# A change to a kernel

A Trainium2 kernel in Tile. Each change is traced through the code before it is run; then its result is given, and at the end why.

## The inputs

From the reference program:

~~~python
kernel_name = 'mk_adj_preln_d4_adj_256_188fe4'
~~~

The reference program's inputs, by name, type and shape:

~~~text
x: float32 [4096, 256]
adj: float32 [4096, 4096]
L0_gnn_W1: float32 [64, 256]
L0_gnn_W2: float32 [64, 64]
L0_gnn_W3: float32 [64, 256]
L0_gnn_U1: float32 [2, 256, 256]
L0_gnn_U2: float32 [2, 256, 256]
L0_gnn_ln_g: float32 [256]
L0_gnn_ln_b: float32 [256]
L1_gnn_W: float32 [256, 256]
L1_gnn_b: float32 [256]
L2_gnn_W: float32 [256, 256]
L2_gnn_a_l: float32 [4, 64]
L2_gnn_a_r: float32 [4, 64]
L3_gnn_weights: float32 [256, 256]
~~~

## The kernel

This version passes the check below. Parts that the changes do not touch are left out, as marked.

~~~python
from contextlib import ExitStack
from itertools import chain, islice
import concourse.bass as bass
import concourse.tile as tile
from concourse import mybir
from concourse._compat import with_exitstack
from concourse.masks import make_identity
F32 = mybir.dt.float32
BF16 = mybir.dt.bfloat16
I32 = mybir.dt.int32
U32 = mybir.dt.uint32
U8 = mybir.dt.uint8
# ... lines 13 to 19 left out
P = 128
N = 4096
D = 256
NB = N // P
DC = D // P
DA = 64
HEADS = 4
# ... lines 27 to 38 left out
CHUNKS = 5
# ... lines 40 to 61 left out
):
    nc = tc.nc
    const = ctx.enter_context(tc.tile_pool(name="const", bufs=1))
# ... lines 65 to 82 left out
    rdeg = const.tile([P, NB], F32, name="rdeg")
# ... lines 84 to 104 left out
    def transposed(pool, psum, src, tag, bufs=None):
# ... lines 106 to 111 left out
    CA = 8
# ... lines 113 to 119 left out
    def adj_product(acc, parts, v, own=None):
        for c in range(NB):
            nc.tensor.matmul(
# ... lines 123 to 126 left out
                stop=(c == NB - 1 and own is None),
            )
        if own is not None:
            nc.tensor.matmul(acc, ident, own, start=False, stop=True)
    def layer0_step(n, vf, va):
        with ExitStack() as st:
# ... lines 133 to 135 left out
            sm = st.enter_context(tc.tile_pool(name=f"sm{n}", bufs=4))
            wk = st.enter_context(tc.tile_pool(name=f"wk{n}", bufs=2))
            one = st.enter_context(tc.tile_pool(name=f"one{n}", bufs=1))
            ps = st.enter_context(tc.tile_pool(name=f"ps{n}", bufs=2, space=PSUM))
            ps1 = st.enter_context(tc.tile_pool(name=f"ps1{n}", bufs=1, space=PSUM))
# ... lines 141 to 168 left out
            def diffuse(b):
                width = vf.shape[2]
                acc = ps1.tile([P, width], F32, name="pr")
                adj_product(acc, load_adj(adj_pool, b), vf, own=vf[:, b, :])
                if n == 0:
                    nc.vector.reciprocal(rdeg[:, b : b + 1], acc[:, D : D + 1])
                xf = wk.tile([P, D], F32, name="xf")
                nc.scalar.mul(xf, acc[:, :D], rdeg[:, b : b + 1])
                return xf
            junk = one.tile([P, N], U8, name="junk")
            def last_kept(es, zs):
                rows = range(len(es))
                thr, t, s, w, u, steps = [], [], [], [], [], []
                for r in rows:
# ... lines 183 to 194 left out
                for h in (8, 4, 2, 1, 0):
                    for r in rows:
                        held(r)
                    up, down = (2.0**h, 2.0**-h) if h else (1.0, 0.5)
                    for r in rows:
                        nc.vector.tensor_scalar(w[r], s[r], thr[r], up - down, op0=ALU.is_ge, op1=ALU.mult)
                    for r in rows:
# ... lines 202 to 204 left out
                for r in rows:
                    nc.vector.tensor_scalar(steps[r], halves, u[r], None, op0=ALU.mult)
                    nc.vector.tensor_scalar_mul(t[r], u[r], 1.5)
                for k in range(MANTISSA):
                    for r in rows:
                        held(r)
                    for r in rows:
# ... lines 212 to 215 left out
                    for r in rows:
# ... lines 217 to 220 left out
            def keep(e, z, t, thr):
# ... lines 222 to 236 left out
                ra = sm.tile([P, 1], F32, name="ra")
                nc.vector.scalar_tensor_tensor(ra, z, 1e-12, total, op0=ALU.mult, op1=ALU.max)
                nc.vector.reciprocal(ra, ra)
                return ra
            def attend(a, ra):
                acc = ps1.tile([P, D], F32, name="pa")
# ... lines 243 to 253 left out
                nc.scalar.mul(xa, acc, ra)
                return xa
            def close(b, xf, xa):
                xb = one.tile([P, D], F32, name="xb")
                nc.sync.dma_start(xb, x[b * P : (b + 1) * P, :])
# ... lines 259 to 271 left out
                norm_relu(h[:, 0, :], xb, mean0, scale0, b)
# ... lines 273 to 282 left out
                nc.gpsimd.tensor_add(y, y, xb)
# ... lines 284 to 290 left out
            for g in range(NB // PAIR):
# ... lines 292 to 296 left out
                for r in range(PAIR):
                    b = PAIR * g + r
                    ra = keep(es[r], zs[r], ts[r], thrs[r])
                    xa = attend(es[r], ra)
# ... lines 301 to 313 left out
    with tc.tile_pool(name="h0", bufs=1) as hp:
        h0 = hp.tile([P, NB, D + 1], F32, name="h0")
        nc.vector.memset(h0[:, :, D : D + 1], 1.0)
        with tc.tile_pool(name="x0", bufs=1) as xp, tc.tile_pool(name="x0s", bufs=4) as xs:
# ... lines 318 to 325 left out
    with tc.tile_pool(name="v1", bufs=1) as vp:
# ... lines 327 to 351 left out
    def convolution(name, w_d, own, finish, bias_d=None):
        with ExitStack() as st:
            vp = st.enter_context(tc.tile_pool(name=f"{name}v", bufs=1))
            adj_pool = st.enter_context(tc.tile_pool(name=f"{name}adj", bufs=12))
            sm = st.enter_context(tc.tile_pool(name=f"{name}sm", bufs=4))
# ... lines 357 to 362 left out
            for b in range(NB):
                acc = ps.tile([P, D], F32, name="acc")
                adj_product(acc, load_adj(adj_pool, b), v, own=v[:, b, :] if own else None)
                finish(wk, b, acc, bias)
    def finish1(wk, b, acc, bias):
        y = wk.tile([P, D], F32, name="y")
        nc.vector.scalar_tensor_tensor(
            y, acc, rdeg[:, b : b + 1], bias, op0=ALU.mult, op1=ALU.add
# ... lines 371 to 376 left out
    CG = 4
    with ExitStack() as st:
        vp = st.enter_context(tc.tile_pool(name="gatv", bufs=1))
        sm = st.enter_context(tc.tile_pool(name="gatsm", bufs=4))
# ... lines 381 to 383 left out
        one = st.enter_context(tc.tile_pool(name="gatone", bufs=1))
        ps = st.enter_context(tc.tile_pool(name="gatps", bufs=2, space=PSUM))
        ps1 = st.enter_context(tc.tile_pool(name="gatps1", bufs=1, space=PSUM))
# ... lines 387 to 403 left out
        for rg in range(N // R):
            b0 = rg * RB
            masks = []
            for g in range(NB // CG):
# ... lines 408 to 410 left out
                for r in range(RB):
                    if g * CG <= b0 + r < (g + 1) * CG:
                        own = at[:, r, b0 + r - g * CG, :]
                        nc.vector.tensor_add(own, own, ident)
# ... lines 415 to 426 left out
            for c in range(NB):
                m = masks[c // CG][:, c % CG, :]
                for h in range(HEADS):
                    by = sr[:, c, h : h + 1]
                    if c == 0:
                        nc.vector.tensor_scalar(most[:, h, :], m, by, None, op0=ALU.add)
                    else:
                        nc.vector.scalar_tensor_tensor(
                            most[:, h, :], m, by, most[:, h, :], op0=ALU.add, op1=ALU.max
# ... lines 436 to 450 left out
            rows = []
            for name, src in (("steep_all", steep), ("flat_all", flat)):
# ... lines 453 to 462 left out
                rows.append(t)
            steep_all, flat_all = rows
# ... lines 465 to 530 left out
):
    nc = tc.nc
    const = ctx.enter_context(tc.tile_pool(name="const", bufs=1))
# ... lines 534 to 566 left out
    rdeg = const.tile([P, NB], F32, name="rdeg")
# ... lines 568 to 572 left out
    near_d, heads_d, base_d, summed_d = (
        dram.tile([N, D], F32, name=f"{name}_d") for name in ("near", "heads", "base", "summed")
# ... lines 575 to 577 left out
    CA = NB // QUARTERS
# ... lines 579 to 585 left out
    def listed_columns(marks, room, ps):
        flat = marks.rearrange("p l q b -> p (l q b)")
        for q in range(QUARTERS):
            own = q * (NB + CA)
            nc.vector.memset(flat[:, own : own + (P + 1) * (CA - 1) + 1 : P + 1], 0.0)
        keys, ramp = room[:, : CA * P], room[:, CA * P : 2 * CA * P]
        nc.gpsimd.iota(
            ramp.rearrange("p (l i) -> p l i", i=P),
            pattern=[[P, CA], [1, P]],
            base=1,
# ... lines 596 to 635 left out
        first = some([1])
        for q in range(QUARTERS):
            nc.vector.memset(first[q * 32 : (q + 1) * 32], q * float(N // QUARTERS))
# ... lines 639 to 641 left out
        nc.vector.tensor_scalar(at, at, first, None, op0=ALU.add)
# ... lines 643 to 652 left out
        nc.vector.scalar_tensor_tensor(at, at, float(NB), chunk, op0=ALU.mult, op1=ALU.add)
        base = some([CHUNKS, NB])
        nc.gpsimd.iota(
            base,
            pattern=[[0, CHUNKS], [N, NB]],
            base=0,
# ... lines 659 to 661 left out
        nc.vector.tensor_add(at, at, base)
        nc.vector.tensor_copy(adj_row, at)
    def gather(out, rows, index):
        nc.gpsimd.indirect_dma_start(
            out, None, rows, bass.IndirectOffsetOnAxis(ap=index, axis=0)
# ... lines 667 to 673 left out
    def sparse_product(acc, ac, v, own):
        for k in range(CHUNKS + 1):
            nc.tensor.matmul(
                acc, ac[:, k, :], v[:, k, :], start=(k == 0), stop=(k == CHUNKS and not own)
            )
        if own:
# ... lines 680 to 683 left out
    sm = layer0.enter_context(tc.tile_pool(name="sm", bufs=4))
    wk = layer0.enter_context(tc.tile_pool(name="wk", bufs=2))
    ps = layer0.enter_context(tc.tile_pool(name="ps", bufs=2, space=PSUM))
    ps1 = layer0.enter_context(tc.tile_pool(name="ps1", bufs=1, space=PSUM))
# ... lines 688 to 739 left out
    def beside(line, *others):
        for _ in line:
            for other in others:
                next(other, None)
# ... lines 744 to 759 left out
    def guess(n, pm):
# ... lines 761 to 767 left out
        pst = ps1.tile([P, NB, 2], F32, name="pst", tag="pa")
# ... lines 769 to 773 left out
                    py = ps.tile([P, 512], F32, name="py", tag="pmisc")
# ... lines 775 to 799 left out
            for _ in range(2):
                nc.vector.tensor_mul(t, y, y)
                nc.vector.scalar_tensor_tensor(t, t, -0.5, v, op0=ALU.mult, op1=ALU.mult)
                nc.vector.scalar_tensor_tensor(y, t, 1.5, y, op0=ALU.add, op1=ALU.mult)
            nc.vector.tensor_mul(y, y, v)
            nc.vector.scalar_tensor_tensor(v, y, -1.2816, v, op0=ALU.mult, op1=ALU.add)
            nc.vector.scalar_tensor_tensor(v, y, 3.5, v, op0=ALU.mult, op1=ALU.min)
            nc.vector.scalar_tensor_tensor(minus_guesses[n][:, bs], mu, -1.0, v, op0=ALU.mult, op1=ALU.subtract)
            yield
    def front(h0, kt, xs):
        pw = ps.tile([P, 4, P], F32, name="pw", tag="pmisc")
        for k in range(DC):
            nc.tensor.transpose(pw[:DA, k, :], w1[:, k, :], ident)
        w1_t = xs.tile([DA, DC, P], F32, name="w1_t")
        nc.scalar.copy(w1_t, pw[:DA, :DC, :])
        for k in range(DC):
            nc.tensor.matmul(
                pw[:, 2 + k, :], w1_t[:, k, :], w22.rearrange("p r m -> p (r m)"), start=True, stop=True
            )
        nc.scalar.copy(wq, pw[:, 2:, :])
        pm = ps1.tile([P, 512], F32, name="pm", tag="pr")
        spread_, scale, shift = (xs.tile([P, NB, k], F32, name=f"x_{k}{i}") for i, k in enumerate((2, 1, 1)))
        turned, pls = {}, {}
        LAG = 6
        def relu(b):
            if b % 4 == 0:
                group = slice(b, b + 4)
                nc.vector.scalar_tensor_tensor(
                    shift[:, group, 0], spread_[:, group, 0], -1.0, scale[:, group, 0], op0=ALU.mult, op1=ALU.mult
                )
            nc.scalar.activation(
                h0[:, b, :], x0[b // 16][:, b % 16, :], AF.Relu, bias=shift[:, b, :], scale=scale[:, b, :]
            )
        for i in range(NB + LAG + 4):
            o = i - LAG
            if i < NB:
                six = sm.tile([P, 6], F32, name="six")
                nc.vector.bn_stats(six, x0[i // 16][:, i % 16, :])
                nc.vector.bn_aggr(spread_[:, i, :], six)
                if i % 4 == 3:
                    group = slice(i - 3, i + 1)
                    var = sm.tile([P, 4], F32, name="var4")
                    nc.vector.tensor_scalar_add(var, spread_[:, group, 1], LN_EPS)
                    nc.gpsimd.tensor_tensor(scale[:, group, 0], var, minus_half[:, :4], op=ALU.pow)
            if 0 <= o + 1 < NB:
                relu(o + 1)
            if 0 <= o < NB:
                if o % 2 == 0:
                    pls[o // 2] = ps.tile([P, 2, 512], F32, name="pl")
                pt = pls[o // 2][:, o % 2, :256].rearrange("p (k i) -> p k i", k=DC)
                for k in range(DC):
                    nc.tensor.transpose(pt[:, k, :], h0[:, o, k * P : (k + 1) * P], ident)
                turned[o] = xs.tile([P, DC, P], F32, name="vt", bufs=3)
                nc.scalar.copy(turned[o], pt)
            if 0 <= o - 1 < NB:
                b = o - 1
                pkq = pls[b // 2][:, b % 2, 256:].rearrange("p (k i) -> p k i", k=2)
                keys(pkq, turned[b])
                half, place = key_place(b)
                nc.vector.tensor_copy(kt[half, place], pkq[half, 0, :])
                nc.vector.tensor_copy(near[:, b * P : (b + 1) * P], pkq[:, 1, :])
                if b % 4 == 3:
                    cols = slice((b - 3) * P, (b + 1) * P)
                    nc.sync.dma_start(q_d[0][:, cols], near[:, cols])
            if 0 <= o - 2 < NB and (o - 2) % 8 == 7:
                by_node(kt, (o - 2) // 8)
            if 0 <= o - 3 < NB and (o - 3) % 8 == 7:
                add_moments((o - 3) // 8, pm)
        guesses = guess(0, pm)
        next(guesses)
        return guesses
    ORDERS = (
        """
    opened below attend2@-1 s1@2 some_maxima flip4@-1 r1@2 flip5@-1 attend3@-1 take4@-1 take5@-1 flip6@-1
    second attend4@-1 take6@-1 attend5@-1 mark s2@2 mark maxima fill flip7@-1 attend6@-1 take7@-1 r2@2 attend7@-1
    order logits0@3 attended@-1 mark turn_pe@-1 third fill turn@-1 exps0@3 keys_pe@-1 logits1@3 cut
    keys@-1 exps1@3 xa_pe@-1 s0@3 mark r0@3 drop copy_xa@-1 s3@2 store_xa@-1 flip0 mark flip1 mark
    take0 h_pe@-1 take1 first r3@2 flip2 attend0 mark mark attend1 store_h@-1 take2 flip3 take3 fill
    """,
        """
    below second_short take4@-1 maxima opened s2@2 attend3@-1 attend4@-1 take5@-1 spread1@-1 r2@2 attend5@-1
    flip6@-1 flip7@-1 fill order logits0@3 take6@-1 normalised@-3 attend6@-1 exps0@3 third fill logits1@3 take7@-1
    exps1@3 stood@-3 cut mix0 s0@3 laid@-3 s3@2 projected@-3 finish@-1 level@-2 mixed0 drop mix1 tabled@-3
    r0@3 r3@2 attend7@-1 shifted@-2 first flip0 spread0 flip1 take0 heads@-1 s1@3 attend0 take1 r1@3 flip2 flip3
    take2 attend1 take3 flip4 attend2 flip5 fill
    """,
    )
    def layer0_step(n, va, kt, own, extra=None):
        end, minus_guess = ends[n], minus_guesses[n]
        state = [{} for _ in range(NB)]
        def small(name, width=1, bufs=None):
            return sm.tile([P, width], F32, name=name, bufs=bufs)
        def logits(b, half):
            s = state[b]
            if half == 0:
                s["sums"] = small("sums", 4)
                s["qb"] = wk.tile([P, P], F32, name="qb")
                nc.sync.dma_start(s["qb"], q_d[n][:, b * P : (b + 1) * P])
            s["pl"] = []
            for j in (2 * half, 2 * half + 1):
                pl = ps.tile([P, 2, 512], F32, name="pl")
                for r in range(2):
                    rows = slice(r * DA, (r + 1) * DA)
                    nc.tensor.matmul(
                        pl[:, r, :],
                        s["qb"][rows],
                        kt[rows, j * 512 : (j + 1) * 512],
                        start=True,
                        stop=True,
                    )
                s["pl"].append((j, pl))
        def exponentials(b):
            s = state[b]
            if "e" not in s:
                s["e"] = e_pool.tile([P, N], F32, name="e")
            for j, pl in s["pl"]:
                nc.scalar.activation(
                    s["e"][:, j * 1024 : (j + 1) * 1024],
                    pl.rearrange("p r c -> p (r c)"),
                    AF.Exp,
                    bias=minus_guess[:, b : b + 1],
                    accum_out=s["sums"][:, j : j + 1],
                )
        def evaluate(b, k, funcs=(AF.Sign, AF.Relu)):
            s = state[b]
            width = PART if k < 2 else N
            if AF.Sign in funcs:
                s["signs"], s["gap"] = small("signs"), small("gap")
                s.setdefault("at", ones)
            for func in funcs:
                nc.scalar.activation(
                    unread[:, :width],
                    s["e"][:, :width],
                    func,
                    bias=s["at"],
                    scale=-1.0,
                    accum_out=s["signs"] if func == AF.Sign else s["gap"],
                )
        def aim(b):
            skip = small("skip", 4)
            nc.vector.scalar_tensor_tensor(
                skip,
                state[b]["sums"],
                (1.0 - TOP_P) * PART / N,
                fours,
                op0=ALU.mult,
                op1=ALU.mult,
                accum_out=end["goal"][:, b : b + 1],
            )
            yield
        def measured(b, k):
            s = state[b]
            width, goal = (PART, end["goal"][:, b : b + 1]) if k < 2 else (N, s["full_goal"])
            pair = s["pair"] = s["next"] if k >= 2 else small("pair", 2)
            low, twice, steep = pair[:, 1:2], small("twice"), small("steep")
            nc.vector.tensor_scalar(twice, s["signs"], float(width), s["at"], op0=ALU.add, op1=ALU.mult)
            yield
            nc.vector.scalar_tensor_tensor(
                low, twice, 0.5, s["gap"], op0=ALU.mult, op1=ALU.subtract
            )
            yield
            nc.vector.scalar_tensor_tensor(
                steep, s["gap"], -0.33 / 0.465, twice, op0=ALU.mult, op1=ALU.add
            )
            yield
            return low, steep, goal
        def stepped(to, m, t):
# ... lines 967 to 975 left out
        def update(b, k):
# ... lines 977 to 992 left out
            pair = small("next_pair", 2, 8)
            yield from stepped(pair[:, 0:1], m, s["at"])
            s["before"], s["next"] = s["pair"], pair
            s["at"] = pair[:, 0:1]
        def bound(b):
# ... lines 998 to 1008 left out
            nc.vector.tensor_sub(diff, s["pair"], s["before"])
            yield
            nc.vector.tensor_add(total, s["pair"], s["before"])
# ... lines 1012 to 1027 left out
            by = small("by")
            nc.vector.tensor_mul(by, square[:, 0:1], square[:, 1:2])
            yield
            nc.vector.scalar_tensor_tensor(by, power, 0.4, by, op0=ALU.mult, op1=ALU.max)
            yield
            nc.vector.scalar_tensor_tensor(by, power, 2.5, by, op0=ALU.mult, op1=ALU.min)
# ... lines 1034 to 1039 left out
            nc.vector.scalar_tensor_tensor(m, low, goal, by, op0=ALU.subtract, op1=ALU.mult)
# ... lines 1041 to 1046 left out
            nc.vector.scalar_tensor_tensor(ahead, final, AHEAD, by, op0=ALU.mult, op1=ALU.mult)
# ... lines 1048 to 1072 left out
        def listing(b):
            first = state[b]["best"].rearrange("p k m -> p (k m)")
            rest = wk.tile([P, SEG * 8], F32, name="rest")
            listed = tops[:, b % 4, 1:]
            for k in range(0, LIST, 8):
                src = rest if k else first
# ... lines 1079 to 1122 left out
        def kept(b):
            s, col = state[b], slice(b, b + 1)
            ra = s["ra"] = small("ra")
            nc.vector.scalar_tensor_tensor(
                ra, end["extra"][:, col], end["t"][:, col], s["held"], op0=ALU.mult, op1=ALU.subtract
            )
            yield
            nc.vector.reciprocal(ra, ra)
            yield
            nc.vector.tensor_scalar_mul(ra, ra, -1.0)
# ... lines 1133 to 1159 left out
        def attend(b, g):
            s = state[b]
            if g == 0:
                s["pa"] = ps1.tile([P, D], F32, name="pa")
            for k in range(4):
                c = 4 * g + k
                nc.tensor.matmul(
                    s["pa"], s["at", g][:, k, :], va[:, c, :D], start=(c == 0), stop=(c == NB - 1)
                )
        def attended(b):
            s = state[b]
            s["xa"] = own.tile([P, D], F32, name="xa", bufs=2)
            nc.scalar.mul(s["xa"], s["pa"], s["ra"])
        def mark(b):
            for q in range(QUARTERS):
                for part in (slice(0, CA // 2), slice(CA // 2, CA)):
                    nc.vector.tensor_reduce(
                        marks[:, part, q, b],
                        state[b]["adj"][q][:, part, :],
                        AX.X,
                        ALU.max,
                        apply_absolute_value=True,
                    )
                    yield
        def turn(b):
            pt = ps.tile([P, 4, P], F32, name="pt", tag="pmisc")
            for v, src in enumerate((state[b]["xa"], va[:, b, :])):
                for k in range(DC):
                    nc.tensor.transpose(pt[:, 2 * v + k, :], src[:, k * P : (k + 1) * P], ident)
            state[b]["pt"] = pt
        def turned(b):
            zt = state[b]["zt"] = own.tile([P, 4, P], F32, name="zt", bufs=2)
            nc.scalar.copy(zt, state[b]["pt"])
        def weighted(b, v):
            pu = ps1.tile([P, 2, D], F32, name="pu", tag="pr")
            for k in range(DC):
                nc.tensor.matmul(
                    pu.rearrange("p u d -> p (u d)"),
                    state[b]["zt"][:, 2 * v + k, :],
                    wu[1 - v][:, k].rearrange("p u d -> p (u d)"),
                    start=(k == 0),
                    stop=(k == DC - 1),
                )
            state[b]["pu"] = pu
        def store_h(b):
            rows = slice(b * P, (b + 1) * P)
            t = own.tile([P, 2, D + 1], F32, name="hu", bufs=2)
            nc.gpsimd.memset(t[:, 0, D:], 1.0)
            nc.scalar.copy(t[:, :, :D], state[b]["pu"])
            nc.sync.dma_start(far_d[rows, :], t[:, 0, :])
            nc.sync.dma_start(near_d[rows, :], t[:, 1, :D])
        def copy_xa(b):
            t = state[b]["hu"] = own.tile([P, 2, D + 1], F32, name="hu", bufs=2)
            nc.scalar.copy(t[:, 0, :D], state[b]["pu"][:, 0, :])
        def store_xa(b):
            rows, t = slice(b * P, (b + 1) * P), state[b]["hu"]
            nc.vector.tensor_add(t[:, 1, :D], va[:, b, :], state[b]["pu"][:, 1, :])
            nc.sync.dma_start(heads_d[rows, :], t[:, 0, :D])
            nc.sync.dma_start(base_d[rows, :], t[:, 1, :D])
        def next_keys_pe(b):
            pkq = state[b]["pkq"] = ps1.tile([P, 2, P], F32, name="pkq", tag="pr")
            keys(pkq, state[b]["zt"])
        def next_keys(b, queries=None):
            cols, pkq = slice(b * P, (b + 1) * P), state[b]["pkq"]
            half, place = key_place(b)
            nc.scalar.copy(kt1[half, place], pkq[half, 0, :])
            q = own.tile([P, P], F32, name="q", bufs=2)
            nc.scalar.copy(q, pkq[:, 1, :])
            nc.sync.dma_start(q_d[1][:, cols], q)
            if queries is not None:
                nc.scalar.copy(queries[:, cols], q)
        def reach(d, k):
            s = state[d]
            ac = s["ac"] = own.tile([P, CHUNKS + 1, P], F32, name="ac", bufs=3)
            if k == 0:
                nc.sync.dma_start(ac[:, CHUNKS, :], adjt[d, :, d, :])
                for i in range(CHUNKS):
                    gather(ac[:, i, :], adj_rows, adj_row[:, i, d : d + 1])
                nc.sync.dma_start(adjc_d[d], ac)
            else:
                nc.sync.dma_start(ac, adjc_d[d])
            s["vg"] = gathered(extra, mixed_d if k else far_d, d, D + 1)
        def mix(d, k):
            s = state[d]
            j = NB * k + d + 2
            if j < NB or NB + 2 <= j < 2 * NB:
                reach(j % NB, k)
            s["pr"] = ps1.tile([P, D if k else D + 1], F32, name="pr")
# ... lines 1248 to 1256 stand in the diff
                t = own.tile([P, D], F32, name="t", bufs=2)
                nc.vector.scalar_tensor_tensor(t, s["pr"][:, :D], by, part, op0=ALU.mult, op1=ALU.add)
                yield
                nc.sync.dma_start(mixed_d[rows, :], t)
                return
            s["h"] = own.tile([P, D], F32, name="h", bufs=8)
            total = small("h_sum")
            nc.vector.scalar_tensor_tensor(
                s["h"], s["pr"], by, part, op0=ALU.mult, op1=ALU.add, accum_out=total
            )
            yield
            s["minus_mean"] = small("minus_mean", 1, 8)
            nc.vector.tensor_scalar_mul(s["minus_mean"], total, -1.0 / D)
# ... lines 1270 to 1279 stand in the diff
            s = state[d]
            s["var"] = small("var")
            junk_sq = own.tile([P, D], BF16, name="junk_sq")
            nc.scalar.activation(
                junk_sq, s["h"], AF.Square, bias=s["minus_mean"], accum_out=s["var"]
# ... lines 1285 to 1292 stand in the diff
            y = s["x1"] = s["h"]
# ... lines 1294 to 1300 stand in the diff
                s = pairs[b] = {}
                two = s["two"] = small("two", 4).rearrange("p (r k) -> p r k", k=2)
                for r, d in enumerate(two_ends(b)):
                    six = small("six", 6)
                    nc.vector.bn_stats(six, state[d]["x1"])
                    nc.vector.bn_aggr(two[:, r, :], six)
                nc.vector.tensor_scalar_add(two[:, :, 1], two[:, :, 1], LN_EPS)
                s["scale"] = small("scale1", 2)
                nc.gpsimd.tensor_tensor(s["scale"], two[:, :, 1], minus_half[:, :2], op=ALU.pow)
        def shifted(b):
            if two_ends(b):
                s = pairs[b]
                s["shift"] = small("shift1", 2)
                nc.vector.scalar_tensor_tensor(
                    s["shift"], s["two"][:, :, 0], -1.0, s["scale"], op0=ALU.mult, op1=ALU.mult
                )
        def normalised(b):
            for r, d in enumerate(two_ends(b)):
                s, h = pairs[b], state[d]["x1"]
                nc.scalar.activation(
                    h, h, AF.Relu, bias=s["shift"][:, r : r + 1], scale=s["scale"][:, r : r + 1]
                )
        def stood(b):
            if two_ends(b):
                pt = pairs[b]["pt"] = ps.tile([P, 4, P], F32, name="pht", tag="pmisc")
                for k in range(4):
                    h = state[two_ends(b)[k // DC]]["x1"]
                    nc.tensor.transpose(pt[:, k, :], h[:, k % DC * P : (k % DC + 1) * P], ident)
        def laid(b):
            if two_ends(b):
                ht = pairs[b]["ht"] = own.tile([P, 4, P], F32, name="ht")
                nc.scalar.copy(ht, pairs[b]["pt"])
        def projected(b):
            if two_ends(b):
                pv = pairs[b]["pv"] = ps.tile([P, 2, D], F32, name="pv", tag="pmisc")
                for k in range(4):
                    nc.tensor.matmul(
                        pv[:, k // DC, :],
                        pairs[b]["ht"][:, k, :],
                        w_gcn[:, k % DC, :],
                        start=(k % DC == 0),
                        stop=(k % DC == DC - 1),
                    )
        def tabled(b):
            if two_ends(b):
                v = own.tile([P, 2, D], F32, name="v1", tag="ht")
                nc.scalar.copy(v, pairs[b]["pv"])
                rows = slice(two_ends(b)[0] * P, (two_ends(b)[0] + 2) * P)
                nc.sync.dma_start(v_d[0][rows, :].rearrange("(r p) d -> p r d", p=P), v)
        def pair(b):
            k, i = (0, b) if b < NB // 2 else (1, b - NB // 2 - 1)
            return [(2 * i + r, k) for r in range(2)] if n == 1 and 0 <= b and 0 <= i < NB // 2 else []
        def two_ends(b):
            return [d for d, k in pair(b) if k]
        lines, pairs = {}, {}
        def line(steps, b, k=None):
            if not 0 <= b < NB:
                return iter(())
# ... lines 1359 to 1370 stand in the diff
            beside(line(update, b + 2, 1), line(bound, b + 1))
        def second_short(b):
            along(line(update, b + 2, 1), islice(line(bound, b + 1), 11))
        def maxima(b):
            late = chain(*[mixed(d, k) for d, k in pair(b - 1)[1:]])
            beside(line(segments, b), line(bound, b + 1), late)
            some(late, 9)
        def order(b):
            along(line(listing, b), line(bound, b + 1))
        def third(b):
            along(line(update, b + 2, 2), line(decide, b))
        def first(b):
            along(chain(line(aim, b + 3), line(update, b + 3, 0)), line(kept, b))
        def of_block(f, *args):
            return lambda b: f(b, *args) if 0 <= b < NB else None
        def of_pair(f, r):
            return lambda b: [f(d, k) for d, k in pair(b)[r : r + 1]]
        calls = {
            "below": of_block(below),
            "cut": of_block(cut),
            "drop": of_block(drop),
            "mark": lambda b: some(line(mark, b), 1),
            "attended": of_block(attended),
            "turn_pe": of_block(turn),
            "turn": of_block(turned),
            "keys_pe": of_block(next_keys_pe),
            "keys": of_block(next_keys),
            "xa_pe": of_block(weighted, 0),
            "h_pe": of_block(weighted, 1),
            "copy_xa": of_block(copy_xa),
            "store_xa": of_block(store_xa),
            "store_h": of_block(store_h),
            "heads": lambda b: some(line(add_heads, b), 9),
            "mix0": of_pair(mix, 0),
            "mix1": of_pair(mix, 1),
            "mixed0": lambda b: [some(mixed(d, k), 9) for d, k in pair(b)[:1]],
            "spread0": lambda b: [spread(d) for d in two_ends(b)[:1]],
            "spread1": lambda b: [spread(d) for d in two_ends(b)[1:]],
            "finish": lambda b: [finish(d) for d in two_ends(b)],
        }
        for f in (opened, some_maxima, second, second_short, maxima, order, third, first):
            calls[f.__name__] = f
        for f in (level, shifted, normalised, stood, laid, projected, tabled):
            calls[f.__name__] = f
        for k in range(4):
            for func in (AF.Sign, AF.Relu):
                calls[f"{'sr'[func == AF.Relu]}{k}"] = of_block(evaluate, k, (func,))
        for h in range(2):
            calls[f"logits{h}"] = of_block(logits, h)
            calls[f"exps{h}"] = of_block(exponentials)
        for g in range(8):
            calls[f"flip{g}"] = of_block(flip, g)
            calls[f"take{g}"] = of_block(take, g)
            calls[f"attend{g}"] = of_block(attend, g)
        table = [(w.split("@") + ["0"])[:2] for w in ORDERS[n].split()]
        def period(b, fill=(), pieces=(0, 0, 0)):
            pieces = iter(pieces)
            for name, off in table:
                if name == "fill":
                    some(fill, next(pieces))
                else:
                    calls[name](b + int(off))
        def close(lists):
            last = NB - 1
            for g in range(4):
                cols = slice(g * 1024, min((g + 1) * 1024, last * P))
                nc.sync.dma_start(near[:, cols], q_d[1][:, cols])
            some(lists, 1)
            pm = ps.tile([P, 2, 512], F32, name="pl").rearrange("p r c -> p (r c)")
            for g in (4, 6):
                flip(last, g)
                flip(last, g + 1)
                attend(last, g - 2)
                attend(last, g - 1)
                take(last, g)
                take(last, g + 1)
                by_node(kt1, g // 2 - 2)
                add_moments(g // 2 - 2, pm)
            by_node(kt1, 2)
            attend(last, 6)
            attend(last, 7)
            add_moments(2, pm)
            attended(last)
            some(lists, 10)
            turn(last)
            turned(last)
            next_keys_pe(last)
            next_keys(last, near)
            by_node(kt1, 3)
            weighted(last, 0)
            add_moments(3, pm)
            copy_xa(last)
            store_xa(last)
            guesses = guess(1, pm)
            next(guesses)
            weighted(last, 1)
            store_h(last)
            verify()
            return guesses
        return period, verify, close
    with ExitStack() as st:
        s0 = st.enter_context(tc.tile_pool(name="s0", bufs=1))
        h0 = s0.tile([P, NB, D], F32, name="h0")
        kt0 = s0.tile([P, N // 2], F32, name="kt0")
        wu = []
        for i, u in enumerate((u1t, u2t)):
            wu.append(s0.tile([P, DC, 2, D], F32, name=f"wu{i}"))
            for n in range(2):
                nc.sync.dma_start(wu[i][:, :, 1 - n, :], u[n].rearrange("(c p) m -> p c m", p=P))
        with tc.tile_pool(name="front", bufs=1) as xs, tc.manual_schedule(engines=MANUAL):
            guesses = front(h0, kt0, xs)
        own = st.enter_context(tc.tile_pool(name="own0", bufs=1))
        adj_pool = st.enter_context(tc.tile_pool(name="adj0", bufs=4))
        with tc.manual_schedule(engines=MANUAL):
            period, verify, close = layer0_step(0, h0, kt0, own, adj_pool)
# ... lines 1486 to 1489 left out
    with ExitStack() as st:
        s1 = st.enter_context(tc.tile_pool(name="s1", bufs=1))
        vg_pool = st.enter_context(tc.tile_pool(name="vg1", bufs=3))
        va1 = s1.tile([P, NB, D], F32, name="va1")
        with tc.manual_schedule(engines=MANUAL):
            period, verify, close = layer0_step(1, va1, kt1, s1, vg_pool)
# ... lines 1496 to 1505 left out
    HW = HEADS * (DK + 1)
# ... lines 1507 to 1528 left out
    with tc.tile_pool(name="heads", bufs=1) as hp:
# ... lines 1530 to 1584 left out
    with ExitStack() as st:
        adj_pool = st.enter_context(tc.tile_pool(name="gcnadj", bufs=6))
        sm = st.enter_context(tc.tile_pool(name="gcnsm", bufs=4))
        wk = st.enter_context(tc.tile_pool(name="gcnwk", bufs=3))
        ps = st.enter_context(tc.tile_pool(name="gcnps", bufs=2, space=PSUM))
        def put(b, pv):
            tab = wk.tile([P, TW], F32, name="tab")
            heads = tab[:, :HW].rearrange("p (h d) -> p h d", h=HEADS)
            sr = pv[:, D + HEADS :]
            nc.scalar.activation(heads[:, :, DK], sr, AF.Exp, scale=SLOPE)
# ... lines 1595 to 1597 left out
            nc.vector.tensor_tensor(
                heads[:, :, :DK],
                pv[:, :D].rearrange("p (h d) -> p h d", h=HEADS),
                heads[:, :, DK:].to_broadcast([P, HEADS, DK]),
# ... lines 1602 to 1612 left out
        with tc.manual_schedule(engines=MANUAL):
            for b in range(NB + LAG + 3):
# ... lines 1615 to 1633 left out
                if b < NB:
                    y = wk.tile([P, D], F32, name="y")
                    nc.vector.scalar_tensor_tensor(
                        y, acc, rdeg[:, b : b + 1], bias, op0=ALU.mult, op1=ALU.add
# ... lines 1638 to 1649 left out
    with ExitStack() as st:
        tab_pool = st.enter_context(tc.tile_pool(name="gattab", bufs=5))
        u_pool = st.enter_context(tc.tile_pool(name="gatu", bufs=2))
        sm = st.enter_context(tc.tile_pool(name="gatsm", bufs=4))
# ... lines 1654 to 1656 left out
        state = [{} for _ in range(NB)]
# ... lines 1658 to 1665 left out
        def entries(b, k):
# ... lines 1667 to 1670 left out
            for h in range(HEADS):
                by = s["tab"][:, k, HW + h : HW + h + 1]
                if h < HEADS - 1:
                    nc.scalar.mul(u[:, k, h, :], t[:, h, :], by)
                else:
                    nc.vector.tensor_scalar(u[:, k, h, :], t[:, h, :], by, None, op0=ALU.mult)
# ... lines 1677 to 1758 left out
    with tc.tile_pool(name="check", bufs=1) as cp, tc.tile_pool(name="checkp", bufs=1, space=PSUM) as pp:
# ... lines 1760 to 1763 left out
        rows = cp.tile([P, 1], F32, name="rows")
        nc.vector.tensor_reduce(rows, good, AX.X, ALU.add)
        count = pp.tile([1, 1], F32, name="count")
        nc.tensor.matmul(count, rows, ones, start=True, stop=True)
# ... lines 1768 to 1839 left out
~~~

## The check

Each version is built for the chip and then run in the instruction-level simulator with its race detector on. The run must end, and the outputs must be finite and agree with the reference within bounds. A version can fail by a data race, a semaphore race, a deadlock, NaN or inf, wrong values, a read of memory that it has not written, or a refusal by the build. The simulator fills memory that was never written with NaN and refuses most reads of bytes that still belong to an earlier tile. Tile gives a tile its slot at its first write; tiles of one tag take their slots in the order in which the code first writes them, while other ready work may be reordered; a deadlock over slots is found when the kernel is built.

## Change 1, to the kernel above

~~~diff
--- before.py
+++ after.py
@@ -1248,9 +1248,7 @@
             sparse_product(s["pr"], s["ac"], s["vg"], True)
         def mixed(d, k):
             s, rows = state[d], slice(d * P, (d + 1) * P)
-            by = rdeg[:, d : d + 1]
-            part = own.tile([P, D], F32, name="part", bufs=2)
-            nc.sync.dma_start(part, (summed_d if k else near_d)[rows, :])
+            by, part = rdeg[:, d : d + 1], s["part"]
             if k == 0:
                 nc.vector.reciprocal(by, s["pr"][:, D:])
                 yield
@@ -1270,10 +1268,8 @@
             yield
         def add_heads(b):
             s, rows = state[b], slice(b * P, (b + 1) * P)
-            base = own.tile([P, D], F32, name="base")
-            nc.sync.dma_start(base, base_d[rows, :])
             t = own.tile([P, D], F32, name="t", bufs=2)
-            nc.vector.scalar_tensor_tensor(t, s["pa"], s["ra"], base, op0=ALU.mult, op1=ALU.add)
+            nc.vector.scalar_tensor_tensor(t, s["pa"], s["ra"], s["base"], op0=ALU.mult, op1=ALU.add)
             yield
             nc.sync.dma_start(summed_d[rows, :], t)
         def spread(d):
@@ -1285,8 +1281,6 @@
             )
         def finish(d):
             s, rows = state[d], slice(d * P, (d + 1) * P)
-            xb = own.tile([P, D], F32, name="xb", bufs=2)
-            nc.sync.dma_start(xb, x[rows, :])
             nc.vector.tensor_scalar(s["var"], s["var"], 1.0 / D, LN_EPS, op0=ALU.mult, op1=ALU.add)
             scale = small("scale")
             nc.gpsimd.tensor_tensor(scale, s["var"], minus_half[:, :1], op=ALU.pow)
@@ -1294,7 +1288,7 @@
             nc.gpsimd.tensor_scalar(y, s["h"], s["minus_mean"], scale, op0=ALU.add, op1=ALU.mult)
             nc.gpsimd.tensor_mul(y, y, g_all)
             nc.gpsimd.tensor_add(y, y, b_all)
-            nc.gpsimd.tensor_add(y, y, xb)
+            nc.gpsimd.tensor_add(y, y, s["xb"])
             nc.sync.dma_start(x1_d[rows, :], y)
         def level(b):
             if two_ends(b):
@@ -1359,12 +1353,22 @@
             if (steps, b, k) not in lines:
                 lines[steps, b, k] = steps(b) if k is None else steps(b, k)
             return lines[steps, b, k]
+        def loaded(d, name, rows, bufs):
+            t = state[d][name] = own.tile([P, D], F32, name=name, bufs=bufs)
+            nc.sync.dma_start(t, rows[d * P : (d + 1) * P, :])
         def opened(b):
             if n == 0 and 0 <= b < NB:
                 state[b]["adj"] = load_adj(extra, b)
             if n == 1 and b in (0, NB // 2):
                 reach(0, b // (NB // 2))
                 reach(1, b // (NB // 2))
+            if n == 1:
+                for d, k in pair(b):
+                    loaded(d, "part", (summed_d if k else near_d), 2)
+                if 0 < b <= NB:
+                    loaded(b - 1, "base", base_d, 1)
+                for d in two_ends(b - 1):
+                    loaded(d, "xb", x, 2)
         def some_maxima(b):
             beside(islice(line(segments, b), 8), line(bound, b + 1))
         def second(b):
~~~

### Trace

**Step 1. The hunks in order.**
- Hunk 1, `mixed`: the tile `part` (`own`, [P, D] F32, bufs=2) and its load from `summed_d` or `near_d` are removed. `s["part"]` is read instead.
- Hunk 2, `add_heads`: the tile `base` (bufs 1) and its load from `base_d` are removed. `s["base"]` becomes the last operand of the vector op.
- Hunk 3, `finish`: the tile `xb` (bufs=2) and its load from `x` are removed.
- Hunk 4, `finish`: the last gpsimd add reads `s["xb"]`.
- Hunk 5: the helper `loaded(d, name, rows, bufs)` is new. `opened(b)` for n == 1 now loads `part` for both members of `pair(b)`, `base` for block b-1 and `xb` for `two_ends(b - 1)`.

**Step 2. Names, shapes and space.** `loaded` allocates `[P, D]` F32 with `name=name`, so the tags are still `part`, `base` and `xb`, with 2, 1 and 2 buffers. The pool `own` is the same, so the per-partition total does not change. `rows` is still used in `mixed` by the store to `mixed_d`, in `add_heads` by the store to `summed_d`, and in `finish` by the store to `x1_d`. The operands stay SBUF F32 tiles of the same shape, on the same engines. PSUM tiles are not altered.

**Step 3. Where `opened` stands in the period.** The second string of `ORDERS` begins `below second_short take4@-1 maxima opened s2@2`. Later in that string come `mix0`, `finish@-1`, `mixed0`, `mix1`, `attend7@-1` and then `heads@-1`. The table calls `calls[name](b + int(off))`, and `opened` is entered as itself, so it gets the raw b.

**Step 4. Slots of `part`.** Could the two loads in `opened(b)` take slots that are still to be read? `mixed0` at period b drains `mixed` for `pair(b)[0]`. The second member is drained by `maxima(b+1)`, whose `late` chain is `pair(b - 1)[1:]` and ends with `some(late, 9)`. `maxima` is named before `opened`. At period 1 the order is: read of part(1), then first writes of part(2) and part(3). At period 16 `pair` gives i = -1 and is empty. At period 17 the tiles for d = 0, 1 are written with all earlier readers already issued. No later read depends on an evicted tile, so these slots cannot close a cycle.

**Step 5. Slots of `base`.** `opened(b)` loads block b-1 for b = 1..32, and `heads@-1` in the same period reads it. With one buffer the next first write comes at b+1, after that read. `base_d` is written by `store_xa` in layer 0. Its last rows come from `store_xa(last)` in layer 0's `close`. Every row therefore has a writer ahead of layer 1.

**Step 6. Slots and source of `xb`.** `two_ends(b - 1)` is nonempty for b = 18..33. `finish@-1` handles the same pair in the same period, after `opened`. For b = 33 the pair is d = 30, 31. `x` is an input, so moving its load is harmless. Two tiles per period meet two slots, each read before the next period's loads.

**Step 7. Source of `part`, k = 0.** For b = 0..15 the loads read `near_d` rows 2b and 2b+1, which layer 0's `store_h` wrote (the last one in `close`). These are in place.

**Step 8. Source of `part`, k = 1.** The writer of `summed_d` is the store in `add_heads(e)`, and `"heads": lambda b: some(line(add_heads, b), 9)` under `heads@-1` runs it in period e+1. So the question is whether each d has passed its period d+1 when `opened` loads it.
- b = 17: i = 0, d = 0, 1. Stores issued in periods 1 and 2. In place.
- b = 24: i = 7, d = 14, 15. Stores in periods 15 and 16. In place.
- b = 31: i = 14, d = 28, 29. Stores in periods 29 and 30. In place.
- b = 32: i = 32 - 16 - 1 = 15, which is below 16, so d = 30, 31. The store for 30 is in period 31. The store for 31 is in period 32, at `heads@-1`, and `opened` stands far ahead of it in that same period.

**Step 9. Can an earlier writer supply rows 31?** Rows 3968..4095 of `summed_d` get their values from `s["pa"]` of block 31, whose last matmuls are `attend7@-1`, again in period 32 and after `opened`. The only printed call of `add_heads` is the `heads` entry. Before the change, `mixed(31, 1)` issued its own load from `maxima(33)`, one period after that store. The driver loop (lines 1496 to 1505) is left out, but `mix1` for d = 31, k = 1 is reachable only through `pair(32)`, so period 32 must be run.

**Step 10. What the machine does.** Dependencies are recorded in the order in which the code issues accesses. The load of rows 31 comes first, so the later store becomes a write after a read and is held behind it. This is an ordered sequence in the wrong direction, which makes it neither a race nor a cycle. `summed_d` is a DRAM tile whose rows 31 hold nothing at that time, so the simulator has NaN there. The DMA reads never-written DRAM into `part`, and `maxima(33)` would add it into `s["h"]` for block 31 and carry it into `x1`.

**Step 11. Weighing.** Names, slots, space, `base` and `xb` all hold. One fault remains, and it is met on every schedule: `opened(32)` loads `summed_d` rows of block 31 before `add_heads(31)` has stored them. The forecast is a read of memory that was never written. A report as NaN is the nearest alternative form of the same fault.

Verdict before the run: it reads memory that it has not written, or goes out of bounds (chance of passing: 4 in 100).

### Result

The version produced NaN or inf.

~~~text
NonfiniteError: summed_d_110 has 32768 nan elements, 100%
~~~

## Trying a fix

Steps 8 to 10 found it: `opened(32)` loads block 31 of `summed_d` before its store. The 32768 NaN elements, 100%, of `summed_d_110` are 128 x 256, that one block. The second member's load must follow `add_heads(31)` yet precede `maxima(33)`; the `heads` entry gives both.

~~~diff
--- before.py
+++ after.py
@@ -1364,5 +1364,5 @@
                 reach(1, b // (NB // 2))
             if n == 1:
-                for d, k in pair(b):
+                for d, k in pair(b)[:1]:
                     loaded(d, "part", (summed_d if k else near_d), 2)
                 if 0 < b <= NB:
@@ -1405,5 +1405,6 @@
             "store_xa": of_block(store_xa),
             "store_h": of_block(store_h),
-            "heads": lambda b: some(line(add_heads, b), 9),
+            "heads": lambda b: [some(line(add_heads, b), 9)]
+            + [loaded(d, "part", (summed_d if k else near_d), 2) for d, k in pair(b + 1)[1:]],
             "mix0": of_pair(mix, 0),
             "mix1": of_pair(mix, 1),
~~~

The list runs the store of block 31 before the load of the same rows. Every first member, 30 included, is stored a period or more before `opened`. Two `part` slots still suffice: `maxima` reads the odd block before the next pair's loads, and no tile is added. The risk is that left-out driver lines skip `heads` in some period or that the first fault hid another; both look small. Chance of passing: 92 in 100.

The patched version passed the check.

The patched version passes the check; it was not run on a chip. The patch cures the fault. It gives up part of the early load: all 32 second members now load behind `heads@-1`, though only block 31 of `summed_d` needed it; those with k = 0 read `near_d`, complete since layer 0. The message gives a size and no block; "that one block" rests on the period count. The first member's, `base` and `xb` loads stay in `opened`.

## Why change 1 failed

The deciding rule: a load must stand in the code after its producer's store, since dependencies follow the order in which the code issues accesses and a later store can only wait for the read. Before the change the load stood inside `mixed`, which `maxima` drains a period later for the second member, and that place alone protected it.

A chip would be harmed too: by the code, block 31 of layer 1 would be built from whatever that DRAM held. That run was not made.

The trace in hindsight. The forecast was right about the cause; the checker reported it as NaN in `summed_d` rather than as a refused read, the alternative that step 11 named. Steps 8 and 9 decided it and hold. Step 9 leans on the left-out driver for period 32 being run, which the result supports. Step 10 expected NaN from unwritten DRAM, and the message agrees; its later path through `maxima(33)` into `s["h"]` does not show in the result. The patched version keeps the `base` and `xb` loads in `opened`, which agrees with steps 5 and 6.

To carry over. When a load from a DRAM scratch tensor is moved earlier in a software-pipelined order, compare the period and the place within it of each block's store and load, above all for the block where the distance between them is smallest, here the last one.
